# A change to a kernel

A Trainium2 kernel in raw Bass. Each change is traced through the code before it is run; then its result is given, and at the end why.

## The inputs

The reference program's inputs, by name, type and shape:

~~~text
L0_attn_x: float32 [8, 512, 128]
L0_attn_W_rvk: float32 [384, 128]
L0_attn_W_out: float32 [128, 128]
L0_attn_time_decay: float32 [128]
L0_attn_time_first: float32 [128]
L0_ffn_Win: float32 [128, 64]
L0_ffn_bin_: float32 [64]
L0_ffn_W1: float32 [64, 16]
L0_ffn_b1: float32 [64, 16]
L0_ffn_W2: float32 [64, 16]
L0_ffn_b2: float32 [64]
L0_ffn_Wout: float32 [64, 128]
L0_ffn_bout: float32 [128]
L0_c: float32 [8, 128]
L0_wmod: float32 [128, 768]
L1_attn_W_Q: float32 [128, 128]
L1_attn_W_K: float32 [128, 128]
L1_attn_W_V: float32 [128, 128]
L1_attn_W_O: float32 [128, 128]
L1_ffn_w_g: float32 [8, 128]
L1_ffn_c_fc: float32 [8, 128, 512]
L1_ffn_c_proj: float32 [8, 512, 128]
L1_c: float32 [8, 128]
L1_wmod: float32 [128, 768]
L2_attn_W_in: float32 [128, 128]
L2_attn_b_in: float32 [128]
L2_attn_W_qkva: float32 [2048, 128]
L2_attn_b_qkva: float32 [2048]
L2_attn_W_y: float32 [128, 512]
L2_attn_b_y: float32 [128]
L2_attn_W_out: float32 [128, 128]
L2_attn_b_out: float32 [128]
L2_attn_h0_re: float32 [8, 32, 32]
L2_attn_h0_im: float32 [8, 32, 32]
L2_ffn_gate_w: float32 [2, 128]
L2_ffn_w1: float32 [2, 128, 512]
L2_ffn_b1: float32 [2, 512]
L2_ffn_w2: float32 [2, 512, 128]
L2_ffn_b2: float32 [2, 128]
L2_ffn_sw1: float32 [128, 512]
L2_ffn_sb1: float32 [512]
L2_ffn_sw2: float32 [512, 128]
L2_ffn_sb2: float32 [128]
L2_c: float32 [8, 128]
L2_wmod: float32 [128, 768]
L3_attn_Wq: float32 [128, 1024]
L3_attn_Wk: float32 [128, 1024]
L3_attn_Wv: float32 [128, 256]
L3_attn_Wa: float32 [128, 8]
L3_attn_Wb: float32 [128, 8]
L3_attn_Wg: float32 [128, 256]
L3_attn_Wo: float32 [256, 128]
L3_attn_A_log: float32 [8]
L3_attn_dt_bias: float32 [8]
L3_attn_conv_q: float32 [1024, 4]
L3_attn_conv_k: float32 [1024, 4]
L3_attn_conv_v: float32 [256, 4]
L3_attn_o_norm_w: float32 [32]
L3_ffn_W_r: float32 [128, 128]
L3_ffn_W_k: float32 [128, 128]
L3_ffn_W_v: float32 [128, 128]
L3_ffn_mu_r: float32 [128]
L3_ffn_mu_k: float32 [128]
L3_c: float32 [8, 128]
L3_wmod: float32 [128, 768]
~~~

## The kernel

This version passes the check below. Parts that the changes do not touch are left out, as marked.

~~~python
from contextlib import ExitStack
import numpy as np
import concourse.bass as bass
from concourse import mybir
F32 = mybir.dt.float32
U32 = mybir.dt.uint32
ALU = mybir.AluOpType
ACT = mybir.ActivationFunctionType
AX = mybir.AxisListType
C = 128
B = 8
T = 512
# ... lines 13 to 18 left out
    def __init__(self, steps, stage, counts, unit=1):
        self.steps, self.stage, self.counts, self.unit, self.n = steps, stage, counts, unit, 0
    def did(self, name=None):
        self.n += self.unit
        if name is not None:
            self.counts[self.stage, self.steps.name, name] = self.n
        return self.unit
    def at(self, name):
        return self.counts.get((self.stage, self.steps.name, name), 1)
class Kernel:
    def __init__(self, nc, counts):
        self.nc, self.counts, self.stack, self.w = nc, counts, ExitStack(), {}
        self.ps = self.stack.enter_context(nc.psum_tensor("ps", [128, 8, 512], F32))
# ... lines 32 to 71 left out
def ts(i, n):
    return slice(i * n, (i + 1) * n)
# ... lines 74 to 182 left out
def layer0(k, q1, k1, v1, qbar, kbar):
    nc = k.nc
    with ExitStack() as s:
        lanes = lambda name, shape: [k.sb(f"l0_{name}{l}", shape, stack=s) for l in range(2)]
        xb, h, ks, er, e1, e2, f1, f2, pm, n1, d1, y = (lanes(name, [C, T]) for name in (
# ... lines 188 to 192 left out
        bank = lambda l, i: k.ps[:, 4 * l + i, :]
        u = k.w["time_first"][:, 0:1]
        wd = k.w_decay[:, 0:1]
        with nc.Fori(0, B // 2) as pair:
# ... lines 197 to 201 left out
            with nc.Block() as block:
                @block.tensor
                def _(e):
# ... lines 205 to 230 left out
                    for l in range(2):
                        e.wait_ge(dve.steps, dve.at(f"q{l}h"))
                        for i, w in enumerate((k.w["W_Q"], k.w["W_K"], k.w["W_V"])):
                            e.matmul(bank(l, (2, 3, 0)[i]), w[:], h[l][:], start=True, stop=True).then_inc(pe.steps, pe.did(f"p{i}_{l}"))
# ... lines 235 to 251 left out
                def _(e):
# ... lines 253 to 255 left out
                    for l in range(2):
                        e.wait_ge(pe.steps, pe.at(f"k{l}"))
                        e.activation(ks[l][:], bank(l, 2), ACT.Copy).then_inc(act.steps, act.did(f"k{l}"))
                        e.wait_ge(dve.steps, dve.at(f"er{l}"))
                        e.activation(er[l][:], er[l][:], ACT.Exp, scale=-1.0).then_inc(act.steps, act.did())
                    for l in range(2):
# ... lines 262 to 268 left out
                        e.activation(f2[l][:], f2[l][:], ACT.Exp).then_inc(act.steps, act.did(f"f2{l}"))
# ... lines 270 to 276 left out
                    for l in range(2):
                        e.wait_ge(pe.steps, pe.at(f"s{l}"))
                        e.activation(er[l][:], bank(l, 2), ACT.Identity, bias=k.w["bin_0"][:, 0:1]).then_inc(act.steps, act.did(f"s{l}"))
# ... lines 280 to 285 left out
                    for l in range(2):
                        e.wait_ge(pe.steps, pe.at(f"mlp{l}"))
                        e.activation(y[l][:], bank(l, 3), ACT.Identity, bias=k.mlp0_const[:, 0:1]).then_inc(act.steps, act.did(f"mlp{l}"))
                    for l in range(2):
                        nq[l].scalar(e)
                    for l in range(2):
                        for i, dst in ((0, q1), (1, k1)):
                            e.wait_ge(pe.steps, pe.at(f"p{i}_{l}"))
                            e.activation(dst[:, batch(l), :].rearrange("p a t -> p (a t)"), bank(l, (2, 3, 0)[i]), ACT.Copy).then_inc(act.steps, act.did(f"cp{i}_{l}"))
                @block.vector
                def _(e):
# ... lines 297 to 304 left out
                    for l in range(2):
                        e.wait_ge(pe.steps, pe.at(f"r{l}"))
                        e.tensor_scalar(er[l][:], bank(l, 0), LEAST, None, ALU.max).then_inc(dve.steps, dve.did(f"er{l}"))
# ... lines 308 to 313 left out
                        e.scalar_tensor_tensor(f2[l][:], ks[l][:], u, pm[l][:], ALU.add, ALU.subtract).then_inc(dve.steps, dve.did(f"f2a{l}"))
                    for l in range(2):
                        e.wait_ge(act.steps, act.at(f"e2{l}"))
                        e.wait_ge(pe.steps, pe.at(f"v{l}"))
                        e.tensor_tensor(e2v[l][:], e2[l][:], bank(l, 3), ALU.mult).then_inc(dve.steps, dve.did())
# ... lines 319 to 321 left out
                    for l in range(2):
                        e.wait_ge(act.steps, act.at(f"f2{l}"))
                        e.tensor_tensor(n2[l][:], f2[l][:], bank(l, 3), ALU.mult).then_inc(dve.steps, dve.did())
                        e.wait_ge(pool.steps, pool.at(f"d1{l}"))
                        e.tensor_tensor(d1[l][:], d1[l][:], f2[l][:], ALU.add).then_inc(dve.steps, dve.did())
# ... lines 327 to 333 left out
                    for l in range(2):
                        e.wait_ge(pe.steps, pe.at(f"att{l}"))
                        e.scalar_tensor_tensor(xb[l][:], bank(l, 1), m0[l][:, GA:GA + 1], xb[l][:], ALU.mult, ALU.add).then_inc(dve.steps, dve.did(f"x1{l}"))
# ... lines 337 to 345 left out
                    for l in range(2):
                        e.wait_ge(pe.steps, pe.at(f"p2_{l}"))
                        e.tensor_copy(v1[:, batch(l), :].rearrange("p a t -> p (a t)"), bank(l, 0)).then_inc(dve.steps, dve.did())
# ... lines 349 to 382 left out
def block_attention(k, q1, k1, v1, idx_row):
# ... lines 384 to 386 left out
    with ExitStack() as s:
# ... lines 388 to 399 left out
        with nc.Fori(0, T // 32 // BLOCKS) as group:
            pe, act, dve, pool, dma = k.stage("attention")
            block_at = lambda q: group * BLOCKS + q
            with nc.Block() as block:
# ... lines 404 to 420 left out
                def _(e):
# ... lines 422 to 428 left out
                    def below_maximum(n):
# ... lines 430 to 435 left out
                        e.tensor_tensor(p[:, n % 2].rearrange("p (g n) k -> p g n k", g=4), scored,
                                        m4.unsqueeze(3).to_broadcast([C, 4, 4, NK]), ALU.subtract).then_inc(dve.steps, dve.did(f"sub{n}"))
# ... lines 438 to 530 left out
def attention_out(k, o1, h1, lg):
    nc = k.nc
    LANES = 4
    with ExitStack() as s:
        lanes = lambda name, shape: [k.sb(f"ao_{name}{l}", shape, stack=s) for l in range(LANES)]
        ob, xb, h, tmp, modb = lanes("ob", [C, T]), lanes("xb", [C, T]), lanes("h", [C, T]), lanes("tmp", [C, 3, T]), lanes("modb", [C, 4, 6])
        bank = lambda l, i: k.ps[:, 2 * l + i, :]
        with nc.Fori(0, B // LANES) as four:
# ... lines 539 to 542 left out
            with nc.Block() as block:
                @block.tensor
                def _(e):
                    for l in range(LANES):
                        e.wait_ge(pool.steps, pool.at(f"ob{l}"))
                        e.matmul(bank(l, 1), k.w["W_O"][:], ob[l][:], start=True, stop=True).then_inc(pe.steps, pe.did(f"att{l}"))
# ... lines 549 to 570 left out
                def _(e):
# ... lines 572 to 580 left out
                    for l in range(LANES):
                        e.wait_ge(pe.steps, pe.at(f"lg{l}"))
                        e.tensor_copy(flat(lg[:, batch(l), :]), bank(l, 0)[:, 0:32]).then_inc(dve.steps, dve.did())
            k.end()
def route(k, lg, gate_rows):
    E, NT = 8, B * T // C
    CAP = int(1.25 * B * T * 2 / E)
    nc = k.nc
    with ExitStack() as s:
# ... lines 590 to 593 left out
        mk = k.sb("rt_mk", [C, NT], stack=s)
# ... lines 595 to 603 left out
        with nc.Block() as block:
            @block.vector
            def _(e):
                e.memset(one[:], 1.0).then_inc(dve.steps, dve.did())
                for c in range(2):
# ... lines 609 to 612 left out
                    e.tensor_tensor(eq[:], eq[:], k.w["rev8"][:].unsqueeze(1).to_broadcast([C, NT, E]), ALU.mult).then_inc(dve.steps, dve.did())
                    e.wait_ge(dve.steps, dve.n)
                    e.tensor_reduce(mk[:], eq[:], AX.X, ALU.max).then_inc(dve.steps, dve.did())
                    e.wait_ge(dve.steps, dve.n)
                    e.tensor_tensor(oh[:, c], eq[:], wide(mk[:]), ALU.is_equal).then_inc(dve.steps, dve.did(f"oh{c}"))
# ... lines 618 to 673 left out
def experts(k, h1, gate_rows):
# ... lines 675 to 677 left out
    with ExitStack() as s:
# ... lines 679 to 684 left out
        with nc.Block() as block:
            @block.sync
            def _(e):
                for b in range(B):
# ... lines 689 to 691 left out
                    e.dma_start(root[:, b % 2], src.to_broadcast([C, E, T])).then_inc(dma.steps, dma.did(f"root{b}"))
# ... lines 693 to 774 left out
def gla(k):
    nc = k.nc
    with ExitStack() as s:
# ... lines 778 to 801 left out
        P = [k.ps[:, i, :] for i in range(8)]
# ... lines 803 to 806 left out
        H = lambda n, g: H0[:, g] if n == 0 else Hs[:, n - 1]
# ... lines 808 to 826 left out
        def stage(name, copy_g, sg, tg, mb, mg, ob):
# ... lines 828 to 834 left out
            with nc.Block() as block:
                @block.gpsimd
                def _(e):
                    def make(what):
                        if what == "center":
                            e.tensor_copy(xb[:], flat(k.X[:, bass.ds(mb, 1), :])).then_inc(pool.steps, pool.did("xb"))
                        elif what == "units":
                            e.wait_ge(act.steps, act.at("rs"))
                            e.tensor_tensor(spare, rs[:], rs[:], ALU.mult).then_inc(pool.steps, pool.did())
                            e.wait_ge(pool.steps, pool.n)
                            e.tensor_tensor(spare, spare, mag, ALU.mult).then_inc(pool.steps, pool.did())
                            e.wait_ge(pool.steps, pool.n)
                            e.tensor_scalar(spare, spare, -0.5, 1.5, ALU.mult, ALU.add).then_inc(pool.steps, pool.did())
                            e.wait_ge(pool.steps, pool.n)
                            e.tensor_tensor(rs[:], rs[:], spare, ALU.mult).then_inc(pool.steps, pool.did())
                    def turn(what):
                        if what == "split":
                            e.wait_ge(dve.steps, dve.at("kh"))
                            e.wait_ge(act.steps, act.at("f2"))
# ... lines 854 to 861 left out
                def _(e):
# ... lines 863 to 923 left out
                    def turn(what):
# ... lines 925 to 930 left out
                    def make(what):
                        if what == "center":
                            e.wait_ge(pool.steps, pool.at("xb"))
                            if tg is not None:
                                e.wait_ge(dve.steps, dve.at("v0"))
                            e.matmul(P[6], k.w["center"][:], xb[:], start=True, stop=True).then_inc(pe.steps, pe.did("center"))
                        elif what == "spread":
                            e.wait_ge(act.steps, act.at("square"))
                            if tg is not None:
                                e.wait_ge(dve.steps, dve.at("v1"))
                            e.matmul(P[7], k.w["mean"][:], tmp[:, 0, :], start=True, stop=True).then_inc(pe.steps, pe.did("spread"))
                        elif what == "hidden":
                            e.wait_ge(dve.steps, dve.at("normed"))
                            e.matmul(P[6], k.w["W_in2"][:], h[:], start=True, stop=True).then_inc(pe.steps, pe.did("z"))
                        elif what == "project":
                            if mg == 0:
                                e.wait_ge(dve.steps, dve.at("u"))
                            elif tg is not None:
                                e.wait_ge(dve.steps, dve.at("v1"))
                            for x, (j, ri) in enumerate(PRODUCTS):
                                if x >= 2:
                                    e.wait_ge(act.steps, act.at(f"p{x - 2}"))
                                elif mg == 0:
                                    e.wait_ge(act.steps, act.at("normed"))
                                e.matmul(P[6 + x % 2], k.w["W_qka"][:, j, ri, mg, :], u[:], start=True, stop=True).then_inc(pe.steps, pe.did(f"p{x}"))
                    def out(what):
# ... lines 957 to 965 left out
                        elif what == "last":
                            e.wait_ge(dve.steps, dve.at("gated"))
                            e.matmul(P[7], k.w["W_out2"][:], h2[:], start=True, stop=True).then_inc(pe.steps, pe.did("out"))
                    in_turn(keys=keys, scores=scores, gains=gains, outputs=outputs, turn=turn, make=make, out=out)
                @block.scalar
                def _(e):
                    def copy(_):
                        for pair in range(2):
                            e.activation(y[:, copy_g, pair], P[4 + pair], ACT.Copy).then_inc(act.steps, act.did(f"copy{pair}"))
                    def keys(_):
                        for r in range(2):
                            e.wait_ge(pe.steps, pe.at(f"kt{r}"))
                            e.activation(KT[:, r], P[6 + r].rearrange("p (i x) -> p i x", i=4), ACT.Copy).then_inc(act.steps, act.did(f"kt{r}"))
# ... lines 979 to 983 left out
                    def make(what):
                        if what == "center":
                            e.wait_ge(pe.steps, pe.at("center"))
                            e.activation(tmp[:, 0, :], P[6], ACT.Square).then_inc(act.steps, act.did("square"))
                        elif what == "spread":
                            e.wait_ge(pe.steps, pe.at("spread"))
                            e.activation(tmp[:, 1, :], P[7], ACT.Ln, bias=k.eps[:, 0:1]).then_inc(act.steps, act.did())
                            e.wait_ge(act.steps, act.n)
                            e.activation(tmp[:, 2, :], tmp[:, 1, :], ACT.Exp, scale=-0.5).then_inc(act.steps, act.did("normed"))
                        elif what == "gate":
                            a = tmp[:, 0, :]
                            e.wait_ge(dve.steps, dve.at("z"))
                            inverse_of_one_plus_exp(a)
                            e.activation(a, a, ACT.Exp, scale=-1.0).then_inc(act.steps, act.did("z"))
                        elif what == "project":
                            for x, (j, ri) in enumerate(PRODUCTS):
                                bias = k.w["b_qka"][:, j, ri, mg:mg + 1]
                                e.wait_ge(pe.steps, pe.at(f"p{x}"))
                                if j == 2:
                                    if mg == 0 and ri == 0:
                                        e.wait_ge(dve.steps, dve.at("u"))
                                    e.activation((mag, spare)[ri], P[6 + x % 2], ACT.Square, bias=bias).then_inc(act.steps, act.did(f"square{ri}"))
                                e.activation(raw[:, mg, j, ri], P[6 + x % 2], ACT.Identity, bias=bias).then_inc(act.steps, act.did(f"p{x}"))
                        elif what == "units":
                            e.wait_ge(dve.steps, dve.at("mag"))
                            e.activation(E3[:, mg], mag, ACT.Ln).then_inc(act.steps, act.did("ln"))
                            e.activation(ln1, mag, ACT.Ln, bias=1.0).then_inc(act.steps, act.did("ln1"))
                            e.wait_ge(act.steps, act.at("ln"))
                            if tg is not None:
                                e.wait_ge(dve.steps, dve.at("unit"))
                            e.activation(rs[:], E3[:, mg], ACT.Exp, scale=-0.5).then_inc(act.steps, act.did("rs"))
                    def turn(what):
# ... lines 1016 to 1039 left out
                    def out(what):
# ... lines 1041 to 1044 left out
                        elif what == "last":
                            e.wait_ge(pe.steps, pe.at("out"))
                            e.activation(o2[:], P[7], ACT.Identity, bias=k.w["b_out2"][:, 0:1]).then_inc(act.steps, act.did("out"))
                    e.preload_act_table_set(EXP_LN)
                    in_turn(copy=copy, keys=keys, make=make, turn=turn, out=out)
                @block.vector
                def _(e):
                    def sums(i):
# ... lines 1053 to 1058 left out
                        msk = lambda n_: k.w["gla_mask"][:, n_:n_ + 1, :].to_broadcast([C, 8, 32])
                        bank = P[2 * (i % 2)]
                        e.tensor_tensor(s_, whole(bank[:, 0:256]), msk(0), ALU.mult).then_inc(dve.steps, dve.did())
                        e.tensor_tensor(later(t_, 1), later(whole(bank[:, 256:512]), 1), later(msk(1), 1), ALU.mult).then_inc(dve.steps, dve.did())
# ... lines 1063 to 1066 left out
                        e.tensor_tensor(later(s_, 2), later(s_, 2), later(whole(P[2 * (i % 2) + 1][:, 0:256]), 2), ALU.add).then_inc(dve.steps, dve.did(f"s{i}"))
                    def states(i):
                        e.wait_ge(pe.steps, pe.at(f"g{i}"))
                        for j in range(4):
                            c_ = 4 * i + j
                            new, end = H(c_ + 1, sg), 32 * c_ + 31
                            e.scalar_tensor_tensor(new[:, 32:96], H(c_, sg)[:, 32:96], F3[:, sg, end:end + 1],
                                                   P[2 * (i % 2) + 1][:, 256 + j * 64:320 + j * 64], ALU.mult, ALU.add).then_inc(dve.steps, dve.did())
                            e.wait_ge(dve.steps, dve.n)
                            e.tensor_scalar(new[:, 0:32], new[:, 64:96], -1.0, None, ALU.mult).then_inc(dve.steps, dve.did(f"h{i}"))
                    def make(what):
                        if what == "center":
                            e.tensor_copy(k.modb[:], k.mod[:, :, :, bass.ds(mb, 1)].rearrange("p l s a -> p l (s a)")).then_inc(dve.steps, dve.did("modb"))
                        elif what == "normed":
                            e.wait_ge(act.steps, act.at("normed"))
                            e.tensor_tensor(tmp[:, 1, :], P[6], tmp[:, 2, :], ALU.mult).then_inc(dve.steps, dve.did())
                            e.wait_ge(dve.steps, dve.n)
                            e.tensor_scalar(h[:], tmp[:, 1, :], m[:, CA:CA + 1], m[:, SA:SA + 1], ALU.mult, ALU.add).then_inc(dve.steps, dve.did("normed"))
                        elif what == "gate":
                            e.wait_ge(pe.steps, pe.at("z"))
                            e.tensor_scalar(u[:], P[6], k.w["b_in2"][:, 0:1], None, ALU.add).then_inc(dve.steps, dve.did())
                            e.wait_ge(dve.steps, dve.n)
                            e.tensor_scalar(tmp[:, 0, :], u[:], LEAST, None, ALU.max).then_inc(dve.steps, dve.did("z"))
                        elif what == "gated":
                            e.wait_ge(act.steps, act.at("z"))
                            e.tensor_tensor(u[:], u[:], tmp[:, 0, :], ALU.mult).then_inc(dve.steps, dve.did("u"))
                        elif what == "units":
                            e.wait_ge(act.steps, act.at("square1"))
                            e.scalar_tensor_tensor(mag, mag, 1e-18, spare, ALU.max, ALU.add).then_inc(dve.steps, dve.did("mag"))
                            e.wait_ge(act.steps, act.at("rs"))
                            e.scalar_tensor_tensor(E3[:, mg], E3[:, mg], LOG_MIN, ln1, ALU.max, ALU.subtract).then_inc(dve.steps, dve.did())
                    def turn(what):
                        if what == "decays":
                            for plane in (R, I):
                                e.tensor_tensor(unit[:, plane], raw[:, tg, 2, plane - 1], rs[:], ALU.mult).then_inc(dve.steps, dve.did("unit"))
                            e.tensor_tensor_scan(L[:, 1:], one[:].to_broadcast([C, T]), E3[:, tg], 0.0, ALU.mult, ALU.add).then_inc(dve.steps, dve.did("L"))
# ... lines 1103 to 1105 left out
                            e.tensor_tensor(blk(F[0][:], 8), l8, l8[:, :, 3:4].to_broadcast([C, 64, 8]), ALU.subtract).then_inc(dve.steps, dve.did("d0"))
                            for half, i in halves:
                                l2 = blk(Lt, 2 * half)
                                mid = l2[:, :, half - 1:half].to_broadcast([C, T // (2 * half), half])
# ... lines 1110 to 1112 left out
                            before = blk(L[:, 0:T], 32)[:, :, 0:1].to_broadcast([C, 16, 32])
                            e.tensor_tensor(blk(F3[:, tg], 32), l32, before, ALU.subtract).then_inc(dve.steps, dve.did())
                            e.tensor_tensor(blk(E3[:, tg], 32), l32[:, :, 31:32].to_broadcast([C, 16, 32]), l32, ALU.subtract).then_inc(dve.steps, dve.did("d3"))
                        elif what == "values":
                            for x in range(2):
                                e.wait_ge(pe.steps, pe.at(f"v{x}"))
                                bias = k.w["b_v2"][:, ts(tg, 256)].rearrange("p (h x) -> p h x", h=4).unsqueeze(1).to_broadcast([C, 2, 4, 64])
                                e.tensor_tensor(V[:, ts(x, 2), ts(tg, 4), 32:96], P[6 + x].rearrange("p (i h x) -> p i h x", i=2, h=4),
                                                bias, ALU.add).then_inc(dve.steps, dve.did(f"v{x}"))
                        elif what in ("run0", "run1"):
# ... lines 1123 to 1130 left out
                            for x in (range(1, 8) if what == "run0" else range(8, 16)):
                                e.wait_ge(dve.steps, dve.n)
                                e.tensor_tensor(A1, cb[:, 0:1, :, x - 1].to_broadcast([C, 2, 32]), ub[:, 1:3, :, x], ALU.mult).then_inc(dve.steps, dve.did())
                                e.tensor_tensor(A2, cb[:, 1:2, :, x - 1].to_broadcast([C, 2, 32]), ub[:, 0:2, :, x], ALU.mult).then_inc(dve.steps, dve.did())
                                e.wait_ge(dve.steps, dve.n)
                                e.tensor_tensor(cb[:, :, :, x], A1, A2, ALU.add).then_inc(dve.steps, dve.did("run"))
                        elif what == "blocks":
# ... lines 1138 to 1146 left out
                            while d < 32:
# ... lines 1148 to 1151 left out
                                e.tensor_tensor(B1, old[:, 1:2, 1:1 + c_].to_broadcast([C, 2, c_]), old[:, 1:3, 1 + d:33], ALU.mult).then_inc(dve.steps, dve.did())
                                e.tensor_tensor(B2, old[:, 2:3, 1:1 + c_].to_broadcast([C, 2, c_]), old[:, 0:2, 1 + d:33], ALU.mult).then_inc(dve.steps, dve.did())
# ... lines 1154 to 1160 left out
                        elif what == "carry":
                            w = lambda ap: ap.rearrange("p r (c x) -> p r c x", x=16)
                            pre = lambda lo: tot[:, 1, lo:lo + 2, 0:32].unsqueeze(3).to_broadcast([C, 2, 32, 16])
                            e.tensor_tensor(w(m1[:, tg]), w(cum[:, 0:1].to_broadcast([C, 2, T])), pre(1), ALU.mult).then_inc(dve.steps, dve.did())
                            e.tensor_tensor(w(m2[:, tg]), w(cum[:, 1:2].to_broadcast([C, 2, T])), pre(0), ALU.mult).then_inc(dve.steps, dve.did())
# ... lines 1166 to 1168 left out
                        elif what == "turned":
                            for j, out_, (p1, p2), name_ in ((0, qh[:, 1:3], (1, 0), "qh"), (1, kh[:], (0, 1), "kh")):
                                wide = lambda ri: raw[:, tg, j, ri:ri + 1].to_broadcast([C, 2, T])
# ... lines 1172 to 1188 left out
                    def out(what):
                        if what == "hidden":
                            e.tensor_copy(modo[:], k.mod[:, :, :, bass.ds(ob, 1)].rearrange("p l s a -> p l (s a)")).then_inc(dve.steps, dve.did("modo"))
                        elif what == "gate":
                            e.wait_ge(pe.steps, pe.at("yz"))
                            e.tensor_scalar(h2[:], P[7], k.w["b_y2"][:, 0:1], None, ALU.add).then_inc(dve.steps, dve.did())
# ... lines 1195 to 1203 left out
                    in_turn(sums=sums, states=states, make=make, turn=turn, out=out)
# ... lines 1205 to 1226 left out
def routed_mlp(k):
    nc = k.nc
    with ExitStack() as s:
# ... lines 1230 to 1236 left out
        P = [k.ps[:, i, :] for i in range(8)]
        pe, act, dve, pool, dma = k.stage("mlp2_start")
        with nc.Block() as block:
            @block.vector
            def _(e):
# ... lines 1242 to 1244 left out
                e.tensor_copy(gate[:], dw[:, 0:1].to_broadcast([C, C])).then_inc(dve.steps, dve.did())
        k.end()
        with nc.Fori(0, B // 2) as pair:
            st = pe, act, dve, pool, dma = k.stage("mlp2")
            batch = lambda l: bass.ds(pair * 2 + l, 1)
            m = [modb[l][:, 2, :] for l in range(2)]
            n = [Norm(k, st, f"n{l}", 3 * l, 3 * l + 1, xb[l][:], h[l][:], m[l], SB_, CB, tmp[l]) for l in range(2)]
            scores, total = (lambda l: P[3 * l + 2]), (lambda l: P[6 + l])
            hidden = lambda i: P[(0, 1, 3, 4)[i % 4]]
# ... lines 1254 to 1310 left out
def delta_rule(k):
    nc = k.nc
    TAPS, NH, NT = 4, 8, 4
    with ExitStack() as s:
# ... lines 1315 to 1319 left out
        QK = k.sb("d_QK", [C, 2, NH, T], stack=s)
# ... lines 1321 to 1332 left out
        D = k.sb("d_D", [C, 2, 4, C], stack=s)
        A, Pm = (k.sb("d_" + n, [C, 6, 4, C], stack=s) for n in ("A", "P"))
# ... lines 1335 to 1338 left out
        P = [k.ps[:, i, :] for i in range(8)]
# ... lines 1340 to 1354 left out
        taps = QK[:].rearrange("p c h t -> p (c h t)")[:, 0:TAPS * 8 * C].rearrange("p (j f) -> p j f", j=TAPS)
        for n in range(2):
            pe, act, dve, pool, dma = k.stage(f"delta_taps{n}")
            with nc.Block() as block:
                @block.sync
                def _(e):
                    src = k.dram["conv_qk"][n].rearrange("(a j) f -> a j f", a=1)
                    e.dma_start(taps, src.to_broadcast([C, TAPS, 8 * C])).then_inc(dma.steps, dma.did("taps"))
                @block.vector
                def _(e):
                    e.wait_ge(dma.steps, dma.at("taps"))
                    for j in range(TAPS):
                        e.tensor_tensor(w_qk[:, j, n], k.w["Wqk3"][:, n], taps[:, j], ALU.mult).then_inc(dve.steps, dve.did())
            k.end()
# ... lines 1369 to 1380 stand in the diff
            if new:
                at[0] += [("norm", 0), ("values", 0), ("values", 1)]
                at[1] += [("norm", 1), ("values", 2), ("values_done", 0), ("values_done", 1)]
                at[2] += [("values", 3), ("values_done", 2)]
                at[3] += [("values_done", 3), ("norm", 2)]
                at[4] += [("keys", 2)]
# ... lines 1387 to 1398 left out
            if u["prev"] is not None:
# ... lines 1400 to 1402 left out
                if u["next"] and u["out"] is not None:
# ... lines 1404 to 1406 left out
            if u["next"]:
# ... lines 1408 to 1427 left out
            if u["next"]:
# ... lines 1429 to 1431 left out
        def block_of(name, units):
# ... lines 1433 to 1442 left out
            def in_turn(make, invert, solve, prepare):
                for u in units:
                    at = pieces(u)
                    if u["g"] is None:
                        for t in range(4 * NI):
                            for piece in at[t]:
# ... lines 1449 to 1454 stand in the diff
                    for i in range(NT):
# ... lines 1456 to 1466 stand in the diff
                        for x in range(3, 6):
                            prepare(u, "rms", x)
                        for x in range(3):
                            prepare(u, "out", x)
            ring, order = {}, []
            def note(u, what, x):
                if (what, x) == ("norm", 2) or what in ("values", "keys") or what == "taps" and x % 2 == 0 or what == "out":
                    order.append((u["tag"], what, x))
# ... lines 1475 to 1477 left out
            def ring_bank(u, what, x):
                return P[4 + ring[u["tag"], what, x] % 3]
# ... lines 1480 to 1497 left out
                return name_, u["g"], i
            with nc.Block() as block:
                @block.tensor
                def _(e):
                    last_made = []
                    def make(u, i, part):
# ... lines 1504 to 1525 stand in the diff
                                rows = ts(j, 32)
                                ins = e.matmul(inv[rows, h], stationary[rows, h], moving[rows, h], start=True, stop=True, tile_position=(32 * j, 32 * j))
                        return ins
                    def invert(u, i, step, l):
                        n, g, c = who(u, i)
                        y = (2 * c + g) % 4
# ... lines 1532 to 1534 left out
                            e.wait_ge(dve.steps, dve.at(f"x{l - 1}{n}"))
                            products(M[:, y, l], X[:, g]).then_inc(pe.steps, pe.did(f"f{l}{n}"))
                        elif step == "x" and l:
                            e.wait_ge(act.steps, act.at(f"f{l}{n}"))
                            e.wait_ge(dve.steps, dve.at(f"y{l - 1}{n}"))
                            products(Y[:, y], F[:, g]).then_inc(pe.steps, pe.did(f"x{l}{n}"))
                        elif step == "y":
# ... lines 1542 to 1556 stand in the diff
                                elif before(u):
                                    e.wait_ge(dve.steps, dve.at(f"S{chunk(before(u), 2)}"))
                                for half, what in ((0, 1), (1, 0)):
                                    for h in range(4):
                                        H = 4 * g + h
                                        ins = e.matmul(b[:, half * 128 + 32 * h:half * 128 + 32 * h + 32], QK[:, what, H, ts(c, C)], S[:, H], start=True, stop=True)
                                ins.then_inc(pe.steps, pe.did(f"s{n}"))
                        elif step == "before":
                            e.wait_ge(dve.steps, dve.at(f"w{j - 1}{n}"))
                            for h in range(4):
                                ins = e.matmul(b[rows, ts(h, 32)], A[:, a, h, rows], W[:, g, h], start=True, stop=True, tile_position=(0, 32 * j))
# ... lines 1568 to 1576 left out
                        else:
                            e.wait_ge(dve.steps, dve.at(f"z{n}"))
                            for h in range(4):
                                ins = e.matmul(b[:, 384 + 32 * h:416 + 32 * h], Pm[:, a, h], zz[:, g, h], start=True, stop=True)
# ... lines 1581 to 1588 left out
                    def prepare(u, what, x):
# ... lines 1590 to 1615 left out
                        elif what == "taps":
                            run, c, H = x // 2, x // 2 % 2, 4 * g + x // 4
# ... lines 1618 to 1622 left out
                            for j in ((0, 1), (2, 3))[x % 2]:
                                ins = e.matmul(b, w_qk[:, j, c, ts(H, C)], hp[:, j:j + T], start=(j == 0), stop=(j == TAPS - 1))
# ... lines 1625 to 1637 left out
                        elif what == "gate" and x == 2:
                            hs = ts(g, 4)
                            e.wait_ge(dve.steps, dve.at(tag + "g"))
                            e.matmul(few[:, 64:80], k.w["upto3"][:], q["g"][:, :, hs], start=True, stop=True)
                            e.matmul(few[:, 80:96], k.w["ones3"][:], q["g"][:, :, hs], start=True, stop=True).then_inc(pe.steps, pe.did(tag + "cum"))
                        elif what == "keys":
# ... lines 1644 to 1649 left out
                            for h in range(4):
                                ins = e.transpose(b[:, ts(h, C)], QK[:, 1, 4 * g + h, ts(x, C)], k.w["ident"][:])
# ... lines 1652 to 1659 left out
                                ins.then_inc(pe.steps, pe.did(f"{tag}oT{x}"))
                            else:
                                e.wait_ge(act.steps, act.at(f"{tag}oT1"))
                                for half in range(2):
                                    ins = e.matmul(b, k.w["Wo3"][:, half, :], OT[:, half], start=(half == 0), stop=(half == 1))
                                ins.then_inc(pe.steps, pe.did(tag + "att"))
# ... lines 1666 to 1675 stand in the diff
                            e.wait_ge(act.steps, act.at(f"a{n}"))
                            for l, levels in enumerate((slice(0, 1), slice(1, 5))):
                                many = levels.stop - levels.start
                                e.tensor_tensor(M[:, a, levels], A32[:, a].unsqueeze(1).to_broadcast([C, many, 4, 32]),
                                                k.w["joins"][:, levels].unsqueeze(2).to_broadcast([C, many, 4, 32]), ALU.mult).then_inc(pool.steps, pool.did(f"c{l}{n}"))
                    def prepare(u, what, x):
# ... lines 1682 to 1685 left out
                        elif what == "scale":
# ... lines 1687 to 1689 left out
                            e.tensor_tensor(gate, gate, k.w["o_norm_w"][:].unsqueeze(1).unsqueeze(1).to_broadcast([C, NT, 4, 32]), ALU.mult).then_inc(pool.steps, pool.did(tag + "weighted"))
                        elif what == "taps_done":
# ... lines 1692 to 1696 left out
                            qk = QK[:, x % 2, 4 * g + x // 2]
                            e.tensor_tensor(squares(x), qk, qk, ALU.mult).then_inc(pool.steps, pool.did(f"{tag}sq{x}"))
                    in_turn(make, lambda *a: None, lambda *a: None, prepare)
                @block.scalar
                def _(e):
                    def make(u, i, part):
                        n, g, c = who(u, i)
                        if part == 0:
                            e.wait_ge(dve.steps, dve.at(f"d{n}"))
                            e.activation(D[:, g], D[:, g], ACT.Exp).then_inc(act.steps, act.did(f"d{n}"))
                        elif part == 2:
                            e.wait_ge(dve.steps, dve.at(f"A{n}"))
                            for j in range(4):
                                e.activation(A32[ts(j, 32), (2 * c + g) % 4], A[ts(j, 32), (2 * c + g) % 6, :, ts(j, 32)], ACT.Copy).then_inc(act.steps, act.did(f"a{n}"))
# ... lines 1711 to 1715 left out
                    def prepare(u, what, x):
# ... lines 1717 to 1735 left out
                        elif what == "taps_done":
                            e.wait_ge(pe.steps, pe.at(f"{tag}run{x}"))
                            e.activation(QK[:, x % 2, 4 * g + x // 2], ring_bank(u, "taps", 2 * x), ACT.Silu).then_inc(act.steps, act.did(f"{tag}run{x}"))
# ... lines 1739 to 1772 left out
                    in_turn(make, invert, lambda *a: None, prepare)
                @block.vector
                def _(e):
                    wide = lambda name_, c, g, w: q[name_][:, c, 4 * g:4 * g + 4].unsqueeze(2).to_broadcast([C, 4, w])
                    eye32 = k.w["eye32"][:].unsqueeze(1).to_broadcast([C, 4, 32])
                    def make(u, i, part):
                        n, g, c = who(u, i)
                        a = (2 * c + g) % 6
                        if part == 0:
                            e.wait_ge(pe.steps, pe.at(f"gb{n}"))
                            if i == NT:
                                e.wait_ge(dve.steps, dve.at(u["tag"] + "gc"))
                            for h in range(4):
# ... lines 1786 to 1802 stand in the diff
                        if l == 0:
                            if made_here(u, i):
                                e.wait_ge(pool.steps, pool.at(f"c0{n}"))
                            e.tensor_tensor(Y[:, y], eye32, M[:, y, 0], ALU.subtract).then_inc(dve.steps, dve.did(f"y0{n}"))
                            e.wait_ge(dve.steps, dve.at(f"y0{n}"))
                            e.transpose(f2(X[:, g]), f2(Y[:, y])).then_inc(dve.steps, dve.did(f"x0{n}"))
                        elif step == "x":
# ... lines 1810 to 1812 left out
                            e.transpose(f2(Y[:, y]), f2(X[:, g])).then_inc(dve.steps, dve.did(f"y{l}{n}"))
# ... lines 1814 to 1816 left out
                    def solve(u, i, step, j):
                        n, g, c = who(u, i)
                        rows, b, s_g = ts(j, 32), bank(c), S[:, ts(g, 4)]
                        if step == "state":
                            e.memset(W[:, g], 0.0).then_inc(dve.steps, dve.did())
                            v = v4(V[:, c, ts(g, 128)])
# ... lines 1823 to 1825 left out
                            else:
# ... lines 1827 to 1829 left out
                                e.tensor_tensor(rv[:, g], v4(b[:, 0:128]), wide("ga", c, g, 32), ALU.mult).then_inc(dve.steps, dve.did())
                                e.tensor_tensor(o1[:, g], v4(b[:, 128:256]), wide("ga", c, g, 32), ALU.mult).then_inc(dve.steps, dve.did())
# ... lines 1832 to 1835 left out
                        elif step == "before":
                            e.wait_ge(pe.steps, pe.at(f"b{j}{n}"))
                            e.tensor_tensor(rv[rows, g], rv[rows, g], v4(b[:, 0:128])[rows], ALU.subtract).then_inc(dve.steps, dve.did(f"r{j}{n}"))
                        elif step == "solve":
                            e.wait_ge(pe.steps, pe.at(f"w{j}{n}"))
                            e.tensor_copy(W[rows, g], v4(b[rows, 256:384])).then_inc(dve.steps, dve.did(f"w{j}{n}"))
# ... lines 1842 to 1847 left out
                        else:
                            e.wait_ge(pe.steps, pe.at(f"o{n}"))
                            new, res = v4(b[:, 256:384]), v4(b[:, 384:512])
                            if c == 0:
                                e.tensor_copy(s_g, new).then_inc(dve.steps, dve.did(f"S{n}"))
                                if u["next"] and u["out"] is not None:
# ... lines 1854 to 1861 left out
                    def prepare(u, what, x):
# ... lines 1863 to 1874 left out
                        elif what == "scale":
                            e.wait_ge(act.steps, act.at(tag + "values3"))
                            vals = V.rearrange("p i (h x) -> p i h x", h=NH)[:, :, hs]
                            e.tensor_tensor(vals, vals, four("kn").unsqueeze(3).to_broadcast([C, NT, 4, 32]), ALU.mult).then_inc(dve.steps, dve.did(tag + "scale"))
                        elif what == "gate" and x == 0:
                            e.wait_ge(pe.steps, pe.at(tag + "ab"))
                            ab = few[:, 0:64].rearrange("p (i x) -> p i x", i=NT)
                            e.tensor_tensor(four("z"), ab[:, :, hs], k.w["dt_bias"][:, hs].unsqueeze(1).to_broadcast([C, NT, 4]), ALU.add).then_inc(dve.steps, dve.did())
# ... lines 1883 to 1888 left out
                        elif what == "gate" and x == 1:
# ... lines 1890 to 1893 left out
                            e.tensor_tensor(four("g"), four("g"), neg_a[:, hs].unsqueeze(1).to_broadcast([C, NT, 4]), ALU.mult).then_inc(dve.steps, dve.did(tag + "g"))
# ... lines 1895 to 1912 left out
                        elif what == "rms":
                            own = u["g"] if x >= 3 else 1 - u["g"]
                            ms, og = q["ms"][:, :, ts(own, 4)], O[:, :, ts(own, 4)]
                            if x % 3 == 0:
                                o2 = f2(D[:, own]).rearrange("p (i h x) -> p i h x", i=NT, h=4)
# ... lines 1918 to 1930 left out
                            else:
                                e.wait_ge(act.steps, act.at(f"{tag}rms{x - 1}"))
                                e.wait_ge(dve.steps, dve.at(f"{tag}gated{x - 1}"))
                                e.tensor_tensor(og, og, ms.unsqueeze(3).to_broadcast([C, NT, 4, 32]), ALU.mult).then_inc(dve.steps, dve.did(tag + "normed"))
# ... lines 1935 to 1941 left out
                    in_turn(make, invert, solve, prepare)
            k.end()
        def unit(tag, g, prev, next_, norm=None, out=None):
            return {"tag": tag, "g": g, "prev": prev, "next": next_, "norm": norm, "out": out}
# ... lines 1946 to 1950 left out
def channel_mix(k):
    nc = k.nc
    with ExitStack() as s:
        lanes = lambda name, shape: [k.sb(f"c_{name}{l}", shape, stack=s) for l in range(2)]
        xb, dl, xr, xk, kk, rr = (lanes(n, [C, T]) for n in ("xb", "dl", "xr", "xk", "kk", "rr"))
        hp, tmp, modb = lanes("hp", [C, T + 1]), lanes("tmp", [C, 3, T]), lanes("modb", [C, 4, 6])
        bank = lambda l, i: k.ps[:, 4 * l + i, :]
        m = [modb[l][:, 3, :] for l in range(2)]
        with nc.Fori(0, B // 2) as pair:
            st = pe, act, dve, pool, dma = k.stage("mix")
            batch = lambda l: bass.ds(pair * 2 + l, 1)
            n = [Norm(k, st, f"n{l}", 4 * l, 4 * l + 1, xb[l][:], hp[l][:, 1:], m[l], SB_, CB, tmp[l]) for l in range(2)]
            with nc.Block() as block:
                @block.gpsimd
                def _(e):
                    for l in range(2):
                        e.tensor_copy(xb[l][:], flat(k.X[:, batch(l), :])).then_inc(pool.steps, pool.did(f"xb{l}"))
                    for l in range(2):
                        e.wait_ge(act.steps, act.at(f"k{l}"))
                        e.tensor_tensor(kk[l][:], kk[l][:], kk[l][:], ALU.mult).then_inc(pool.steps, pool.did(f"k2{l}"))
                @block.tensor
                def _(e):
# ... lines 1973 to 1975 left out
                    for l in range(2):
                        e.wait_ge(dve.steps, dve.at(f"xr{l}"))
                        e.matmul(bank(l, 2), k.w["W_r3"][:], xr[l][:], start=True, stop=True).then_inc(pe.steps, pe.did(f"r{l}"))
                        e.wait_ge(dve.steps, dve.at(f"xk{l}"))
                        e.matmul(bank(l, 3), k.w["W_k3"][:], xk[l][:], start=True, stop=True).then_inc(pe.steps, pe.did(f"k{l}"))
                    for l in range(2):
                        e.wait_ge(pool.steps, pool.at(f"k2{l}"))
                        e.matmul(bank(l, 0), k.w["W_v3"][:], kk[l][:], start=True, stop=True).then_inc(pe.steps, pe.did(f"v{l}"))
                @block.scalar
                def _(e):
# ... lines 1986 to 1988 left out
                    for l in range(2):
                        e.wait_ge(pe.steps, pe.at(f"k{l}"))
                        e.activation(kk[l][:], bank(l, 3), ACT.Relu).then_inc(act.steps, act.did(f"k{l}"))
# ... lines 1992 to 1998 left out
                def _(e):
# ... lines 2000 to 2011 left out
                    for l in range(2):
                        e.wait_ge(pe.steps, pe.at(f"r{l}"))
                        e.tensor_scalar(rr[l][:], bank(l, 2), LEAST, None, ALU.max).then_inc(dve.steps, dve.did(f"r{l}"))
                    for l in range(2):
                        e.wait_ge(act.steps, act.at(f"r{l}"))
                        e.wait_ge(pe.steps, pe.at(f"v{l}"))
                        e.tensor_tensor(rr[l][:], rr[l][:], bank(l, 0), ALU.mult).then_inc(dve.steps, dve.did())
# ... lines 2019 to 2068 left out
def layouts(i):
# ... lines 2070 to 2140 left out
    o["upto3"], o["ones3"] = o["upto"].copy(), o["ones"].copy()
# ... lines 2142 to 2160 left out
~~~

## The check

Each version is built for the chip and then run in the instruction-level simulator with its race detector on. The run must end, and the outputs must be finite and agree with the reference within bounds. A version can fail by a data race, a semaphore race, a deadlock, NaN or inf, wrong values, a read of memory that it has not written, or a refusal by the build. The simulator fills memory that was never written with NaN and refuses most reads of bytes that still belong to an earlier tile.

## Change 1, to the kernel above

~~~diff
--- before.py
+++ after.py
@@ -1369,12 +1369,15 @@
         f2 = lambda ap: ap.rearrange("p h t -> p (h t)")
         v4 = lambda ap: ap.rearrange("p (h t) -> p h t", h=4)
         inv, mk, few = v4(P[0][:, 0:128]), P[1], P[3]
-        bank = lambda i: P[(2, 7)[i % 2]]
+        pair = [P[x].rearrange("p (h w x) -> p w h x", h=2, w=2) for x in (1, 7)]
+        bank = lambda i: P[2]
         squares = lambda x: sq[:, x % 4]
         INVERT = [("x", 0)] + [(step, l) for l in range(1, 4) for step in "fx"] + [("f", 4), ("y", 4)]
         SOLVE = [("state", 0), ("solve", 0)] + [(step, j) for j in range(1, 4) for step in ("before", "solve")] + [("finish", 0)]
         MAKE = {0: 0, 3: 1, 6: 2}
+        MAKE_SECOND = {0: 3, 2: 0, 4: 1, 6: 2}
         NI = len(INVERT)
+        EARLY = NI - 1
         def pieces(u):
             at = {t: [] for t in range(4 * NI)}
             new = u["next"] and u["norm"] is not None
@@ -1449,6 +1452,8 @@
                                 if piece[0] in ("values", "values_done", "scale") or piece in (("keys", 2), ("keys_done", 2)):
                                     continue
                                 prepare(u, *piece)
+                            if t == 3 * NI - 1:
+                                make(u, NT, 3)
                             if t >= 27 and t - 27 in MAKE:
                                 make(u, NT, MAKE[t - 27])
                         continue
@@ -1456,11 +1461,14 @@
                         for turn, (step, l) in enumerate(INVERT):
                             if i or u["prev"] is not None:
                                 solve(u, i - 1, *SOLVE[turn])
-                            if turn in MAKE and (i + 1 < NT or u["next"]):
-                                make(u, i + 1, MAKE[turn])
+                            parts = MAKE if i else MAKE_SECOND
+                            if turn in parts and (i + 1 < NT or u["next"]):
+                                make(u, i + 1, parts[turn])
                             invert(u, i, step, l)
                             for piece in at[NI * i + turn]:
                                 prepare(u, *piece)
+                            if turn == EARLY and (i + 2 < NT or i + 2 == NT and u["next"]):
+                                make(u, i + 2, 3)
                     if not u["next"]:
                         for step in SOLVE:
                             solve(u, NT - 1, *step)
@@ -1504,22 +1512,19 @@
                         n, g, c = who(u, i)
                         t = ts(c, C)
                         if part == 0:
-                            if i == NT:
-                                e.wait_ge(dve.steps, dve.at(u["tag"] + "g"))
                             if last_made:
                                 e.wait_ge(dve.steps, dve.at(f"A{last_made[-1]}"))
                             last_made.append(n)
-                            for h in range(4):
-                                ins = e.matmul(mk[:, ts(h, C)], q["g"][:, c, 4 * g + h:4 * g + h + 1].to_broadcast([C, C]), k.w["upto3"][:], start=True, stop=True)
-                            ins.then_inc(pe.steps, pe.did(f"gb{n}"))
-                        else:
-                            if i == NT and part == 1:
+                            e.wait_ge(pool.steps, pool.at(f"u{n}"))
+                            e.matmul(mk, k.w["ones3"][:], f2(D[:, g]), start=True, stop=True).then_inc(pe.steps, pe.did(f"gb{n}"))
+                        elif part == 1:
+                            if i == NT:
                                 e.wait_ge(act.steps, act.at(u["tag"] + "run7"))
-                            e.wait_ge(dve.steps, dve.at((f"d{n}", f"P{n}")[part - 1]))
+                            e.wait_ge(dve.steps, dve.at(f"d{n}"))
                             for h in range(4):
                                 H = 4 * g + h
-                                ins = e.matmul(mk[:, ts(h, C)], QK[:, 1, H, t], QK[:, part - 1, H, t], start=True, stop=True)
-                            ins.then_inc(pe.steps, pe.did((f"kq{n}", f"kk{n}")[part - 1]))
+                                ins = e.matmul(pair[h // 2][:, :, h % 2], QK[:, 1, H, t], QK[:, :, H, t], start=True, stop=True)
+                            ins.then_inc(pe.steps, pe.did(f"kk{n}"))
                     def products(stationary, moving):
                         for h in range(4):
                             for j in range(4):
@@ -1542,15 +1547,15 @@
                             e.wait_ge(act.steps, act.at(f"f{l}{n}"))
                             e.wait_ge(dve.steps, dve.at(f"y{l - 1}{n}"))
                             products(F[:, g], Y[:, y]).then_inc(pe.steps, pe.did(f"y{l}{n}"))
-                    outs = {}
+                    outs = []
                     def solve(u, i, step, j):
                         n, g, c = who(u, i)
                         rows, a, y = ts(j, 32), (2 * c + g) % 6, (2 * c + g) % 4
                         b = bank(c)
                         if step == "state":
-                            if c % 2 in outs:
-                                e.wait_ge(dve.steps, dve.at(f"out{outs[c % 2]}"))
-                            outs[c % 2] = n
+                            if outs:
+                                e.wait_ge(dve.steps, dve.at(f"out{outs[-1]}"))
+                            outs.append(n)
                             if c:
                                 if i >= 1:
                                     e.wait_ge(dve.steps, dve.at(f"S{who(u, i - 1)[0]}"))
@@ -1666,10 +1671,19 @@
                     in_turn(make, invert, solve, prepare)
                 @block.gpsimd
                 def _(e):
+                    made = []
                     def make(u, i, part):
                         n, g, c = who(u, i)
                         a = (2 * c + g) % 4
-                        if part == 0:
+                        if part == 3:
+                            if i == NT:
+                                e.wait_ge(dve.steps, dve.at(u["tag"] + "g"))
+                            if made:
+                                e.wait_ge(dve.steps, dve.at(f"A{made[-1]}"))
+                            made.append(n)
+                            e.tensor_tensor(D[:, g], k.w["upto3"][:].unsqueeze(1).to_broadcast([C, 4, C]),
+                                            q["g"][:, c, 4 * g:4 * g + 4].unsqueeze(2).to_broadcast([C, 4, C]), ALU.mult).then_inc(pool.steps, pool.did(f"u{n}"))
+                        elif part == 0:
                             e.wait_ge(act.steps, act.at(f"d{n}"))
                             e.tensor_tensor(D[:, g], D[:, g], k.w["upto3"][:].unsqueeze(1).to_broadcast([C, 4, C]), ALU.mult).then_inc(pool.steps, pool.did(f"d{n}"))
                         elif part == 2:
@@ -1786,17 +1800,18 @@
                                 e.tensor_scalar(D[:, g, h], mk[:, ts(h, C)], q["gc"][:, c, 4 * g + h:4 * g + h + 1], 0.0,
                                                 ALU.subtract, ALU.min).then_inc(dve.steps, dve.did(f"d{n}"))
                         elif part == 1:
-                            e.wait_ge(pe.steps, pe.at(f"kq{n}"))
+                            e.wait_ge(pe.steps, pe.at(f"kk{n}"))
                             e.wait_ge(pool.steps, pool.at(f"d{n}"))
-                            e.tensor_tensor(Pm[:, a], v4(mk), D[:, g], ALU.mult).then_inc(dve.steps, dve.did(f"P{n}"))
-                        else:
+                            for x in range(2):
+                                e.tensor_tensor(Pm[:, a, ts(x, 2)], pair[x][:, 0], D[:, g, ts(x, 2)], ALU.mult).then_inc(dve.steps, dve.did(f"P{n}"))
+                        elif part == 2:
                             if i == NT:
                                 e.wait_ge(dve.steps, dve.at(u["tag"] + "gam"))
                             e.wait_ge(dve.steps, dve.at(f"P{n}"))
                             e.tensor_tensor(D[:, g], D[:, g], wide("gam", c, g, C), ALU.mult).then_inc(dve.steps, dve.did(f"dg{n}"))
-                            e.wait_ge(pe.steps, pe.at(f"kk{n}"))
                             e.wait_ge(dve.steps, dve.at(f"dg{n}"))
-                            e.tensor_tensor(A[:, a], v4(mk), D[:, g], ALU.mult).then_inc(dve.steps, dve.did(f"A{n}"))
+                            for x in range(2):
+                                e.tensor_tensor(A[:, a, ts(x, 2)], pair[x][:, 1], D[:, g, ts(x, 2)], ALU.mult).then_inc(dve.steps, dve.did(f"A{n}"))
                     def invert(u, i, step, l):
                         n, g, c = who(u, i)
                         y = (2 * c + g) % 4
~~~

### Trace

1. Hunks in order.
 - Names: `pair` views P[1] and P[7]; `bank(i)` becomes P[2] for every chunk; `MAKE_SECOND` and `EARLY` are added.
 - Opening unit (`g` None): `make(u, NT, 3)` at t = 26.
 - Main loop: part tables chosen by `i`, plus a part 3 for chunk i+2 after turn 8.
 - PE `make`: one 512-column matmul of `ones3` with `D[:, g]`; one 256-column matmul per head into `pair`; the `kq` step is gone.
 - PE `solve`: `outs` becomes a list.
 - Pool: part 3 writes `D[:, g]` and raises `u{n}`.
 - DVE: reads of `pair` replace reads of `mk`; the `kk` wait moves to part 1.

2. Shapes of `pair`. "p (h w x) -> p w h x" with h=2, w=2 gives x=128; the flat column is 256h+128w+x. `pair[h // 2][:, :, h % 2]` is [128, 2, 128], contiguous, one bank. The moving operand `QK[:, :, H, t]` is [128, 2, 128] with step NH*T = 4096 elements. w=0 is key times query (old part 1), w=1 is key times key (old part 2). DVE reads `pair[x][:, 0]` as [128, 2, 128] for heads 2x and 2x+1, matching `D[:, g, ts(x, 2)]` and `Pm[:, a, ts(x, 2)]`. Each instruction has one PSUM input. Head order agrees.

3. Does `start=True` on the second head of a bank spoil the first? The Trainium skill's PSUM page says the first-matmul flag clears bits and not data, and nothing accumulates here, so both halves stay.

4. Value of `gb`. Old: sum over k of g[k,h]*upto3[k,n]. New: pool writes upto3[k,n]*g[k,h] into `D[:, g]` as [128,4,128], and `ones3` sums over k on every output row. `ones3` is a copy of `ones`, already used for totals beside `cum`. The same quantity comes out, given an all-ones matrix; its definition is left out. 512 fp32 columns fill one bank exactly.

5. Which part 3 precedes which part 0? NI = 1+6+2 = 9, EARLY = 8.
 - i=0: turn 0 part 3 of chunk 1, turn 2 part 0, turn 4 part 1, turn 6 part 2; turn 8 part 3 of chunk 2.
 - i=1: chunk 2 parts 0, 1, 2 at turns 0, 3, 6; turn 8 part 3 of chunk 3.
 - i=2: chunk 3; turn 8 part 3 of chunk NT if `next`.
 - i=3: chunk NT under `next`; i+2 = 5 adds nothing.
 - Opening unit: part 3 at t=26, then parts at 27, 30, 33.
 Each chunk gets exactly one part 3 before its part 0. Other engines have no branch for part 3 in the printed `make` bodies, and the former PE and DVE `else` branches became `elif`.

6. Does pool overwrite `D[:, g]` while chunk i+1 still uses it? At the end of trip i, `made[-1]` is chunk i+1, and pool waits on `A{made[-1]}`. `counts` keeps the last increment under a name, so this is the second x of the A pair, the last reader of D. Earlier accesses (gb on PE, exp on ACT, mask on pool) all precede it by the chain gb, d, act d, pool d, P, dg, A. The first pool part in a block has no wait, but the previous chunk lies in an earlier block that closed with `k.end()`.

7. D in the other direction: DVE part 0 writes D after `gb{n}`, which completes only after PE has read D, and gb waited for `pool.at(f"u{n}")`. Closed by that pair of waits.

8. D as scratch in `rms`: `o2 = f2(D[:, own])`, with own = 1-g for x < 3. Pool now writes `D[:, 1-g]` for chunk NT after t=26, where previously DVE wrote it from t=27 on. Pool waits for A of chunk 3, issued at t=24 on DVE. Vector work issued before that is covered, since the PSUM page gives that queue as strict FIFO. An `rms` scratch access issued after it would race. The previous unit's last chunk finishes at t=8, so the piece can start from about t=9; its real slot is among the left-out `at` lines. No printed line puts it late. The x = 3 to 5 calls that `in_turn` itself issues follow the tail, with no next part 3.

9. `q["g"]`: PE lost its wait on `u["tag"] + "g"`, but pool part 3 has it for i == NT and PE reaches it through `u{n}`. Can pool at t=26 hang on it? Gate x=1 had to precede d of the same chunk from t=27 anyway, and DVE's work up to there needs only earlier pool pieces as far as printed. Later overwrites of a half come after DVE d of its last chunk, which follows gb, which follows the pool read.

10. P[1] and P[7] reuse. gb overwrites P[1] after `A{last_made[-1]}`; kk overwrites both banks after `d{n}`, DVE's last read of mk (four increments, last kept). P[7]'s last reads are A of the previous chunk, covered by the gb wait earlier in PE order. The removed wait on `P{n}` guarded the kq product against kk; each now has its own columns. `run7` still guards QK for i == NT and, being ACT's eighth run, covers query and key planes.

11. Single solve bank P[2]. Chunk k+1's `state` on PE waits for `out{outs[-1]}`, chunk k's. Chunk k's DVE `finish` is at turn 8, the next `state` at turn 0. Could `new` in columns 256:384 be read after `out`? For c > 0 the PE also waits on `S` of the preceding chunk before its state products; the exact order in `finish` is left out. For c = 0 the preceding chunk is c = 3. Does this deadlock? DVE reaches `out` needing PE `o{n}`, issued one turn before. There is no cycle.

12. Is P[7] used elsewhere in this function? The ring gives P[4] to P[6], `few` is P[3], `inv` P[0]. Printed lines show only the old `bank` on P[7], now moved away. The name `pair` is used as a loop variable in other functions; no printed line of `delta_rule` rebinds it.

13. Legality: pool's two inputs and its output lie in SBUF, so the no-PSUM rule holds. All steps count per engine, so new names add ordered increments.

14. Weighing: the D, mk and `pair` reuse is closed by the waits on A, `u{n}`, `gb{n}` and `d{n}`. The riskiest access is pool's early write of `D[:, 1-g]` against `rms` scratch; the A wait closes it if that piece is issued before t=24, which the room after t=8 allows. A race there is the main alternative; the forecast is a pass.

Verdict before the run: it passes the check (chance of passing: 77 in 100).

### Result

The version passed the check. It also gave the right result on a Trainium2 chip.

## Why change 1 passed

A near version deadlocked:

~~~text
DeadlockException: Deadlock detected!
simulate(): machine quiescent with 76 timeline(s) still parked — deadlock:
  core 0 I-14025: parked on SemWait { wait: SyncWait { sync_type: semaphore, id: 103, ant_name: Some("gpsimd_steps"), wait_mode: sem_ge_imm, wait_value: Some(1), wait_reg: None }, receive_overhead_ns: 29 }
  core 0 I-14885: parked on SemWait { wait: SyncWait { sync_type: semaphore, id: 101, ant_name: Some("scalar_steps"), wait_mode: sem_ge_imm, wait_value: Some(1), wait_reg: None }, receive_overhead_ns: 35 }
[cut]
~~~

From that version to this one:

~~~diff
--- before.py
+++ after.py
@@ -1376,4 +1376,5 @@
         SOLVE = [("state", 0), ("solve", 0)] + [(step, j) for j in range(1, 4) for step in ("before", "solve")] + [("finish", 0)]
         MAKE = {0: 0, 3: 1, 6: 2}
+        MAKE_SECOND = {0: 3, 2: 0, 4: 1, 6: 2}
         NI = len(INVERT)
         EARLY = NI - 1
@@ -1461,6 +1462,7 @@
                             if i or u["prev"] is not None:
                                 solve(u, i - 1, *SOLVE[turn])
-                            if turn in MAKE and (i + 1 < NT or u["next"]):
-                                make(u, i + 1, MAKE[turn])
+                            parts = MAKE if i else MAKE_SECOND
+                            if turn in parts and (i + 1 < NT or u["next"]):
+                                make(u, i + 1, parts[turn])
                             invert(u, i, step, l)
                             for piece in at[NI * i + turn]:
~~~

It could most easily break where a chunk's part 3 must run before its part 0. PE part 0 waits with `e.wait_ge(pool.steps, pool.at(f"u{n}"))`, and only Pool part 3 raises `u{n}`. The end-of-trip call `make(u, i + 2, 3)` serves chunks 2, 3 and NT, and the opening unit serves its own NT. Chunk 1 gets its part 3 only from `MAKE_SECOND = {0: 3, 2: 0, 4: 1, 6: 2}`, chosen by `parts = MAKE if i else MAKE_SECOND`.

The near version lacks exactly those lines, so chunk 1's `u{n}` is never recorded and `at` falls back to 1. PE then waits for `gpsimd_steps` to reach 1. Pool's part 0 waits on `act.at(f"d{n}")`, which needs DVE's `d{n}`, which needs that PE matmul. The message fits: waits on `gpsimd_steps` and `scalar_steps`, both for value 1. It gives instruction numbers but no engine, so the pairing with PE and Pool is likely, not certain. The rule comes from the code: a wait needs an increment that does not itself depend on the waiter.

Here chunk 1's part 3 is issued at turn 0, before part 0 at turn 2, and needs no result of chunk 1. Reuse of `D[:, g]` is held by `dve.at(f"A{made[-1]}")`, or, while `made` is still empty, by the end of the earlier block.

The trace in hindsight. Step 5 decided it: it ran the part tables and found one part 3 ahead of every part 0, chunk 1's included, which is the point the near version breaks.

Step 11 is false in "issued one turn before": `SOLVE` has nine entries with `("finish", 0)` at index 8, so PE issues `o{n}` in the same turn 8 in which DVE waits for it. The no-cycle finding still holds, as the pass shows: PE's finish waits on DVE's `z{n}`, whose increment is among the left-out lines.

Step 8 rested on left-out `at` lines for when the `rms` scratch runs, and step 9's no-hang claim on "as far as printed". The pass settles both doubts for the simulator; the separate chip result was right. Step 4's all-ones `ones3` also rested on a left-out definition, which the right values support.

To carry over. When part of a pipelined stage moves ahead by one or more trips, list for every chunk, above all the first ones, which call now issues that part and check that it precedes the wait on its increment, since a name never recorded falls back here to a wait for 1.
